# A change to a kernel

A Trainium2 kernel in raw Bass for eight cores. Each change is traced through the code before it is run; then its result is given, and at the end why.

## The inputs

From the reference program:

~~~python
kernel_name = 'mk_hybrid_d2_jaxref_1024_d737d4'
~~~

The reference program's inputs, by name, type and shape, before any split over the cores:

~~~text
L0_attn_a_x: float32 [8, 2048, 1024]
L0_attn_a_W_qkv: float32 [3072, 1024]
L0_attn_a_W_out: float32 [1024, 1024]
L0_attn_a_b_out: float32 [1024]
L0_attn_b_W_q: float32 [1024, 1024]
L0_attn_b_W_k: float32 [1024, 1024]
L0_attn_b_W_v: float32 [1024, 1024]
L0_attn_b_W_o: float32 [1024, 1024]
L0_attn_b_k_lod1: float32 [64, 2048]
L0_attn_b_v_lod1: float32 [64, 2048]
L0_attn_b_k_lod2: float32 [64, 2048]
L0_attn_b_v_lod2: float32 [64, 2048]
L0_ffn_w12: float32 [8, 2048, 1024]
L0_ffn_w3: float32 [8, 1024, 1024]
L0_ffn_shared_w1: float32 [4096, 1024]
L0_ffn_shared_w2: float32 [4096, 1024]
L0_ffn_shared_w3: float32 [1024, 4096]
L0_ffn_router_w: float32 [8, 1024]
L0_ffn_expert_bias: float32 [8]
L1_attn_a_W_DQ: float32 [1024, 32]
L1_attn_a_b_DQ: float32 [32]
L1_attn_a_W_UQ: float32 [32, 1024]
L1_attn_a_b_UQ: float32 [1024]
L1_attn_a_W_DKV: float32 [1024, 32]
L1_attn_a_b_DKV: float32 [32]
L1_attn_a_W_UK: float32 [32, 1024]
L1_attn_a_b_UK: float32 [1024]
L1_attn_a_W_UV: float32 [32, 1024]
L1_attn_a_b_UV: float32 [1024]
L1_attn_a_W_QR: float32 [32, 256]
L1_attn_a_b_QR: float32 [256]
L1_attn_a_W_KR: float32 [1024, 32]
L1_attn_a_b_KR: float32 [32]
L1_attn_a_W_O: float32 [1024, 1024]
L1_attn_a_b_O: float32 [1024]
L1_attn_b_Wq_w: float32 [1024, 1024]
L1_attn_b_Wq_b: float32 [1024]
L1_attn_b_Wk_w: float32 [1024, 1024]
L1_attn_b_Wk_b: float32 [1024]
L1_attn_b_Wv_w: float32 [1024, 1024]
L1_attn_b_Wv_b: float32 [1024]
L1_attn_b_Wo_w: float32 [1024, 1024]
L1_attn_b_Wo_b: float32 [1024]
L1_ffn_ln_gamma: float32 [1024]
L1_ffn_ln_beta: float32 [1024]
L1_ffn_mu: float32 [1024, 16, 16]
L1_ffn_scale: float32 [1]
L1_ffn_w1: float32 [16, 1024, 256]
L1_ffn_b1: float32 [16, 256]
L1_ffn_w2: float32 [16, 256, 1024]
L1_ffn_b2: float32 [16, 1024]
~~~

## The kernel

This version passes the check below. Parts that the changes do not touch are left out, as marked.

~~~python
import numpy as np
import ml_dtypes
from contextlib import ExitStack, contextmanager
import concourse.bass as bass
import concourse.mybir as mybir
from concourse.bass_utils import run_bass_kernel_spmd
F32 = mybir.dt.float32
BF16 = mybir.dt.bfloat16
AF = mybir.ActivationFunctionType
ALU = mybir.AluOpType
AX = mybir.AxisListType
BF = ml_dtypes.bfloat16
D = 1024
N = 2048
NT = N // 128
DC = D // 128
# ... lines 17 to 40 left out
        for half in range(2):
# ... lines 42 to 145 left out
class P:
# ... lines 147 to 160 left out
    def put(self, eng, fn, inc, wait):
        w = []
        for it in wait:
            if it is None:
                continue
            self.sem(it[0])
            if self.passed[eng].get(it[0], 0) >= it[1]:
                continue
            self.passed[eng][it[0]] = it[1]
            w = [x for x in w if x[0] != it[0]] + [it]
        tok = None
        if inc:
            self.sem(inc)
            self.cnt[inc] += 16 if inc.startswith("D") else 1
            tok = (inc, self.cnt[inc])
        self.q[eng].append((fn, inc, w))
        return tok
    def mm(self, fn, wait=(), inc=True):
        return self.put("tensor", fn, "pe" if inc else None, wait)
    def ve(self, fn, wait=()):
        return self.put("vector", fn, "dve", wait)
    def sc(self, fn, wait=()):
        return self.put("scalar", fn, "act", wait)
    def po(self, fn, wait=()):
        return self.put("gpsimd", fn, "gp", wait)
    def _emit(self, eng, fn, inc, wait):
# ... lines 187 to 192 left out
        return self.put(eng, fn, inc, w + list(wait or []))
# ... lines 194 to 203 left out
    def dwait(self, tok, eng=None):
# ... lines 205 to 207 left out
    def mmgroup(self, entries):
        last = None
        nn = len(entries)
        for i, (fn, w) in enumerate(entries):
            last = self.t(lambda e, fn=fn, i=i: fn(e, i == 0, i == nn - 1), wait=w)
# ... lines 213 to 215 left out
        tok = None
# ... lines 217 to 220 left out
    def bar(self, engines=("tensor", "vector", "scalar", "gpsimd")):
        waits = [(s, cc) for s, cc in self.cnt.items() if cc > 0]
        for en in engines:
            self.put(en, None, None, waits)
# ... lines 225 to 228 left out
    def flush(self, blk):
        for en in ENGINES:
# ... lines 231 to 233 left out
            def runner(e, items=items):
                for fn, inc, waits in items:
                    ahead = waits if fn is None else waits[:-1]
# ... lines 237 to 258 left out
def _sbt(nc, name, shape, dt):
    _UNIQ[0] += 1
    return nc.sbuf_tensor(f"{name}_{_UNIQ[0]}", shape, dt)
def _pst(nc, name, shape, dt):
    _UNIQ[0] += 1
    return nc.psum_tensor(f"{name}_{_UNIQ[0]}", shape, dt)
def make_ctx(nc, es, p, W, io_names):
    c = Ctx()
    c.nc, c.es, c.p, c.W = nc, es, p, W
    c.hbm = {}
    for name, arr in W.items():
        dt = BF16 if arr.dtype == BF else F32
        c.hbm[name] = nc.dram_tensor(name, list(arr.shape), dt, kind="ExternalInput").ap()
    for name, shape, kind in io_names:
        c.hbm[name] = nc.dram_tensor(name, shape, F32, kind=kind).ap()
    sb = lambda nm, sh, dt=F32: es.enter_context(_sbt(nc, "S_" + nm, sh, dt))
    c.sb = sb
    c.xT = [sb(f"xT{i}", [128, N]) for i in range(DC)]
    c.yT = [sb(f"yT{i}", [128, N], BF16) for i in range(DC)]
    c.ident = sb("ident", [128, 128], BF16)
# ... lines 279 to 285 stand in the diff
    c.epscol = sb("epscol", [128, 1])
    return c
def load_consts(c):
    p = c.p
    p.v(lambda e: e.memset(c.epscol[:], 1e-5))
    p.v(lambda e: e.memset(c.ones_bf[:], 1.0))
    tok = p.dma(lambda e: e.dma_start(
        out=c.tri[:], in_=c.hbm["mask_step"][:, STEP_OFF:STEP_OFF + 128]))
    for nm, dst in (("ident_bf", c.ident), ("ones_col_bf", c.ones_col_bf),
                    ("ones_row_bf", c.ones_row_bf)):
        tok = p.dma(lambda e, nm=nm, dst=dst: e.dma_start(out=dst[:], in_=c.hbm[nm]))
# ... lines 297 to 301 left out
        self.free = []
def ln_bufs(c, E, double=False):
    L = Ctx()
    L.xb = [E(_sbt(c.nc, f"nxb{i}", [128, 512], BF16)) for i in range(4)]
    L.sq = [E(_sbt(c.nc, f"nsq{i}", [128, 512], BF16)) for i in range(4)]
# ... lines 307 to 323 left out
def ln_stats(c, L, nb, bsum, bsq, xtok):
    p = c.p
    sl = slice(512 * nb, 512 * (nb + 1))
    for i in range(DC):
# ... lines 328 to 331 left out
        sq = p.sc(lambda e, r=r, i=i: e.activation(L.sq[r][:], c.xT[i][:, sl], AF.Square),
# ... lines 333 to 339 left out
        last = (L.xbfree[r], L.sqfree[r])
# ... lines 341 to 346 left out
    bsum.free = [mean]
    bsq.free = [var]
# ... lines 349 to 359 left out
def ln_norm(c, L, nb, stats, ytok, gcol=None, bcol=None, gtok=()):
    p = c.p
    mean, rs = stats
    sl = slice(512 * nb, 512 * (nb + 1))
# ... lines 364 to 382 left out
def load_wide(c, name, dst, col0, cols, sem, wait=()):
    src = c.hbm[name].rearrange("(i p) c -> p i c", p=128)
    tok = None
    for h in range(2):
        tok = c.p.put("gpsimd", lambda e, h=h: e.dma_start(
            out=dst[:, 4 * h:4 * h + 4, :], in_=src[:, 4 * h:4 * h + 4, col0:col0 + cols]),
            sem, wait)
    return tok
def emit_attn(c, cfg):
# ... lines 392 to 394 left out
    with scope(c) as ses:
        E = ses.enter_context
        vt = E(_sbt(nc, "avt", [128, NT, 1024], BF16))
        kt_ = [E(_sbt(nc, f"akt{i}", [128, N], BF16)) for i in range(2)]
        wqk = [[E(_sbt(nc, f"awqk{i}{j}", [128, DC, 128], BF16)) for j in range(2)]
               for i in range(2)]
# ... lines 401 to 403 left out
        nb_mx = E(_sbt(nc, "anbm", [128, 8], F32))
        nb_t = E(_sbt(nc, "anbt", [128, 8], F32))
        nbias = [E(_sbt(nc, f"anb{i}", [128, 1], F32)) for i in range(2)]
        qa = [E(_sbt(nc, f"aqa{i}", [128, N], BF16)) for i in range(4)]
        ps = E(_pst(nc, "aps", [128, 8 * 512], F32))
        bank = [Bank(ps[:, 512 * i:512 * (i + 1)]) for i in range(8)]
# ... lines 410 to 416 left out
        w_t = {}
        def load_qk(pr, wait=()):
            w_t[pr] = [load_wide(c, cfg["w" + k], wqk[pr % 2][j], cfg[k + "off"] + 128 * pr,
                                 128, f"Dw{k}{pr % 2}", wait) for j, k in enumerate("qk")]
# ... lines 421 to 423 left out
        for j, nm in enumerate(("bq_col", "bk_col", "bout_col")):
# ... lines 425 to 429 left out
        ytok = {}
        v_t = {}
        qk_t = {}
        rot = [0]
        proj_banks = [bank[i] for i in (0, 1, 2, 3)]
        def nxt(banks):
            rot[0] += 1
            return banks[rot[0] % len(banks)]
        def v_tile(nt, b, h):
            yt = ytok[nt // 4]
            tok = p.group([lambda e, st, sp, i=i: e.matmul(
                b.ap, c.yT[i][:, 128 * nt:128 * (nt + 1)],
                wvo[:, i, 512 * h:512 * h + 512], start=st, stop=sp) for i in range(DC)],
                b.free + [yt[-1], wv_t[h]])
            dst = vt[:, nt, 512 * h:512 * h + 512]
            if bv[0] is None:
                ev = p.ve(lambda e: e.tensor_copy(dst, b.ap), [tok])
            else:
                ev = p.ve(lambda e: e.tensor_tensor(
                    dst, b.ap, bv[0][:, 512 * h:512 * h + 512], ALU.add), [tok, bv[1]])
            b.free = [ev]
            v_t[nt] = ev
            return tok
        def qk_block(pr, j, nb, b, wait=()):
            sl = slice(512 * nb, 512 * (nb + 1))
            w = wqk[pr % 2][j]
            for i in range(DC):
                tok = p.mm(lambda e, i=i: e.matmul(
                    b.ap, w[:, i, :], c.yT[i][:, sl], start=(i == 0), stop=(i == DC - 1)),
                    b.free + [ytok[nb][-1], w_t[pr][j]] if i == 0 else (), inc=(i == DC - 1))
                if i < DC - 1:
                    yield
            dst = qa[pr] if j == 0 else kt_[pr % 2]
            s = scale if j == 0 else 1.0
            if cfg.get("bq_col"):
                ev = p.ve(lambda e: e.tensor_scalar(
                    dst[:, sl], b.ap, bcols[:, 8 * j + pr:8 * j + pr + 1], s,
                    ALU.add, ALU.mult), [tok] + b_t + list(wait))
            else:
                ev = p.ve(lambda e: e.tensor_scalar_mul(dst[:, sl], b.ap, s),
                          [tok] + list(wait))
            b.free = [ev]
            qk_t[(pr, j, nb)] = ev
            qk_t[(pr, "mm")] = tok
            yield
        nb_free = [None]
        nb_tok = {}
        exp_last = {}
# ... lines 478 to 532 left out
        pt = [E(_sbt(nc, f"apt{i}", [128, 2, 512], BF16)) for i in range(3)]
# ... lines 534 to 540 left out
        fb = [bank[6], bank[7]]
        for _ in norm_bound(0, fb):
            pass
        wo_t = p.put("gpsimd", lambda e: e.dma_start(
            out=wvo[:, 0:4, :], in_=c.hbm[cfg["wo"]].rearrange("(i p) c -> p i c", p=128)[:, 0:4, :]),
            "Dwo", [wv_last])
        wo_t = p.put("gpsimd", lambda e: e.dma_start(
            out=wvo[:, 4:8, :], in_=c.hbm[cfg["wo"]].rearrange("(i p) c -> p i c", p=128)[:, 4:8, :]),
            "Dwo", [wv_last])
        ao_t = {}
        def outproj(qb):
            sl = slice(512 * qb, 512 * (qb + 1))
            for oc in range(DC):
                b = nxt(fb)
                for i in range(DC):
                    tok = p.mm(lambda e, i=i, oc=oc, b=b: e.matmul(
                        b.ap, wvo[:, i, 128 * oc:128 * (oc + 1)], qa[i][:, sl],
                        start=(i == 0), stop=(i == DC - 1)),
                        b.free + [ao_t[(7, qb)], wo_t] if i == 0 else (), inc=(i == DC - 1))
                    if i < DC - 1:
                        yield
                b.free = [p.ve(lambda e, oc=oc, b=b: e.scalar_tensor_tensor(
                    c.xT[oc][:, sl], b.ap, bcols[:, 16 + oc:17 + oc], c.xT[oc][:, sl],
                    ALU.add, ALU.add), [tok] + b_t + xadd)]
                yield
        def next_pair(pr, kfree):
            for j in range(2):
                for nb in range(4):
                    yield from qk_block(pr, j, nb, nxt(fb),
                                        ln_done + ([kfree] if j == 1 else []))
            if pr + 1 < 8:
                load_qk(pr + 1, [qk_t[(pr - 1, "mm")]])
            yield from norm_bound(pr, fb)
        steps = []
        for pr in range(8):
# ... lines 576 to 579 left out
        per_pair = len(steps) // 8
        fill = []
        def run_fill(n):
            while n > 0 and fill:
                try:
                    next(fill[0])
                    n -= 1
                except StopIteration:
                    fill.pop(0)
        exps = {}
        avs = {}
        s_last = {}
# ... lines 592 to 660 left out
    dt = lambda n, s, d: nc.dram_tensor(n, s, d, kind="Internal").ap()
    c.mw = [dt(f"mwbf{u}", [1024, 4096], BF16) for u in range(6)]
    c.ytok = dt("mytok", [N, 1024], BF16)
# ... lines 664 to 667 left out
def moe_cast(c, n, wait=()):
    for _ in range(n):
# ... lines 670 to 674 left out
        c.mw_t = c.p.put("gpsimd", lambda e, u=u, rows=rows: e.dma_start(
            out=c.mw[u][rows, :], in_=c.hbm["moe_u"][u, rows, :]), "Dmc", wait)
def emit_moe(c):
# ... lines 678 to 680 left out
    with scope(c) as ses:
        E = ses.enter_context
# ... lines 683 to 693 left out
        pair = E(_sbt(nc, "mpair", [128, 2, NT, 2], F32))
        ps = E(_pst(nc, "mps", [128, 8 * 512], F32))
        bank = [Bank(ps[:, 512 * i:512 * (i + 1)]) for i in range(8)]
        rot = [0]
        def nxt(banks):
            rot[0] += 1
            return banks[rot[0] % len(banks)]
        s12_t, s3_t = {}, {}
        def load_s12(k, wait=()):
            if k < 32:
                s12_t[k] = p.put("gpsimd", lambda e: e.dma_start(
                    out=sw12[k % 3][:], in_=c.hbm["moe_sw12_p"][k]), f"Dms{k % 3}", wait)
        def load_s3(u, wait=()):
            if u < 8:
                s3_t[u] = p.put("gpsimd", lambda e: e.dma_start(
                    out=sw3[u % 2][:], in_=c.hbm["moe_sw3_p"][u]), f"Dmt{u % 2}", wait)
# ... lines 710 to 715 left out
        for nm, dst in (("m_ltri", tri), ("m_idf", idf), ("m_tokid", tokid)):
            cst = p.put("sync", lambda e, nm=nm, dst=dst: e.dma_start(
                out=dst[:], in_=c.hbm[nm]), "Dmq", ())
        with scope(c) as les:
# ... lines 720 to 775 left out
            V = lambda fn, w=(): p.ve(fn, w)
# ... lines 777 to 796 left out
            mt = V(lambda e: e.tensor_tensor(mk[:], gt[:], eq[:], ALU.add), [a])
# ... lines 798 to 939 left out
        def routed():
# ... lines 941 to 947 left out
            def turn(src, dst, wait, wfree):
# ... lines 949 to 1044 left out
        for _ in range(26):
# ... lines 1046 to 1053 left out
        for x in collect():
            for _ in range(2):
                next(sh, 0)
        for _ in sh:
            pass
        p.barall()
def emit_l0b(c):
    p, nc = c.p, c.nc
    SC = 1.0 / 8.0
    with scope(c) as ses:
        E = ses.enter_context
        qa = [E(_sbt(nc, f"bqa{i}", [128, N], BF16)) for i in range(8)]
        vt = [E(_sbt(nc, f"bvt{i}", [128, NT, 256], BF16)) for i in range(2)]
        kt_ = [E(_sbt(nc, f"bkt{i}", [128, N], BF16)) for i in range(2)]
        wbuf = E(_sbt(nc, "bwb", [128, 8192], BF16))
        lent6, lent7 = c.xT[6][:].bitcast(BF16), c.xT[7][:].bitcast(BF16)
        cos2, sin2 = lent6[:, 0:N], lent6[:, N:2 * N]
# ... lines 1071 to 1076 stand in the diff
        k1sb = E(_sbt(nc, "bk1", [128, 64], BF16))
        nb_mx = E(_sbt(nc, "bnbm", [128, 8], F32))
        nb_t = E(_sbt(nc, "bnbt", [128, 8], F32))
        nbias = [E(_sbt(nc, f"bnb{i}", [128, 2], F32)) for i in range(2)]
        ps = E(_pst(nc, "bps", [128, 8 * 512], F32))
        bank = [Bank(ps[:, 512 * i:512 * (i + 1)]) for i in range(8)]
        fb = [bank[6], bank[7]]
        wqk = [[wbuf[:, 1024 * (2 * i + j):1024 * (2 * i + j + 1)].rearrange(
# ... lines 1085 to 1087 left out
        wo = wbuf[:].rearrange("p (i x) -> p i x", i=DC)
        w_t = {}
        wv_t = {}
        def load_qk(pr, wait=()):
            w_t[pr] = [p.put("gpsimd", lambda e, j=j, k=k: e.dma_start(
                out=wqk[pr % 2][j], in_=c.hbm[f"l0b_w{k}_p"][pr]), f"Dw{k}{pr % 2}", wait)
                for j, k in enumerate("qk")]
        def load_v(g, wait=()):
            wv_t[g] = p.put("gpsimd", lambda e: e.dma_start(
# ... lines 1097 to 1105 stand in the diff
        p.dma(lambda e: e.dma_start(out=edge[:], in_=c.hbm["l0b_edge"]))
        c_t = p.dma(lambda e: e.dma_start(out=eb2[:], in_=c.hbm["l0b_e128"]))
        ytok = {}
        rot = [0]
        def nxt(banks):
            rot[0] += 1
            return banks[rot[0] % len(banks)]
        v_t = {}
        v_mm = {}
        qk_t = {}
        nb_tok = {}
        exp_last = {}
# ... lines 1118 to 1137 stand in the diff
                if nb < 4:
                    st = ln_stats(c, L, nb, bank[4 + 2 * (nb % 2)], bank[5 + 2 * (nb % 2)],
                                  None)
                    ytok[nb] = []
# ... lines 1142 to 1149 stand in the diff
            rope_t = p.put("gpsimd", lambda e: e.dma_start(out=sin2, in_=c.hbm["rope_sin2"]),
# ... lines 1151 to 1231 stand in the diff
                    ro = 64 * h
                    tok = p.mm(lambda e, g=g, ro=ro, b=b: e.matmul(
                        b.ap[ro:ro + 64, 0:64], kl2[ro:ro + 64, 64 * g:64 * (g + 1)],
# ... lines 1235 to 1248 stand in the diff
                        ro = 64 * h
                        tok = p.mm(lambda e, q=q, nt=nt, h=h, ro=ro, bs=bs: e.matmul(
                            bs[h].ap[:, 64 * q:64 * (q + 1)],
                            qa[pr][ro:ro + 64, 128 * nt:128 * (nt + 1)],
# ... lines 1253 to 1260 stand in the diff
                    for q in range(8):
                        mx = p.ve(lambda e, q=q, h=h, v3=v3: e.max(t8[h][:, q, :], v3[:, q, :]),
                                  [tok, t8_free[h]])
                    ge = p.ve(lambda e, h=h, v3=v3: e.tensor_tensor(
# ... lines 1265 to 1278 stand in the diff
                        tok = p.mm(lambda e, q=q, tv=tv: e.transpose(
                            tv[:, 128 * q:128 * (q + 1)],
# ... lines 1281 to 1311 stand in the diff
        m_t = {}
        m_free = {}
        mk = [0]
        def edge_mask(pr, qb, j):
            r = mk[0] % 6
            k = mk[0]
# ... lines 1318 to 1324 stand in the diff
                tok = p.mm(lambda e, h=h, ro=ro: e.matmul(
                    bs[h].ap[:, 0:128], eb2[ro:ro + 64, 128 * kt:128 * (kt + 1)],
                    selT[pr % 2][ro:ro + 64, q0:q0 + 128], start=True, stop=True),
                    w, inc=(h == 1))
                w = ()
            for h in range(2):
                m = p.ve(lambda e, h=h: e.tensor_tensor(
                    mring[r][:, h, :], bs[h].ap[:, 0:128], edge[:], ALU.max),
# ... lines 1333 to 1378 stand in the diff
                tl = [(kt, "sel", 0) for kt in range(max(0, 4 * qb - 4))]
                tl += [(4 * qb - 4 + j, "edge", j) for j in range(4)] if qb else []
                tl += [(4 * qb + j, "diag", j) for j in range(4)]
                for idx, (kt, kind, j) in enumerate(tl):
                    steps.append((pr, qb, kt, kind, j, idx == 0, idx == len(tl) - 1))
        per_pair = len(steps) // 8
        exps = {}
        avs = {}
        fin = [None]
        def score_step(t):
# ... lines 1389 to 1395 stand in the diff
                tok = p.mm(lambda e, h=h, ro=ro: e.matmul(
                    sb2[:, h, q0:512], kt_[pr % 2][ro:ro + 64, 128 * kt:128 * (kt + 1)],
                    qa[pr][ro:ro + 64, 512 * qb + q0:512 * (qb + 1)],
                    start=True, stop=(kind == "diag")), w, inc=(h == 1 and kind == "diag"))
                w = ()
            if kind != "diag":
                w = [sel_t[(pr, qb // 2)], c_t]
                for h in range(2):
                    ro = 64 * h
                    tok = p.mm(lambda e, h=h, ro=ro: e.matmul(
                        sb2[:, h, :], eb2[ro:ro + 64, 128 * kt:128 * (kt + 1)],
                        selF[pr % 2][ro:ro + 64, 512 * qb:512 * (qb + 1)],
                        start=False, stop=True), w, inc=(h == 1))
                    w = ()
            s_last[pr] = tok
            col = 0 if kind == "diag" else 1
# ... lines 1412 to 1427 stand in the diff
                    pb[:, :, 128 * j:128 * j + 128], ALU.mult, ALU.mult), [ex, m])
                m_free[k] = ex
            exps[t] = ex
# ... lines 1431 to 1437 stand in the diff
                col = 128 * (pr % 2) + 64 * h
                p.mm(lambda e, h=h, col=col: e.matmul(
                    ob.ap[64 * h:64 * h + 64, q0:512], vt[g % 2][:, kt, col:col + 64],
                    pb[:, h, q0:512], start=first, stop=last), w, inc=False)
                w = ()
            w = sb_.free if first else ()
            for h in range(2):
                tok = p.mm(lambda e, h=h: e.matmul(
                    sb_.ap[64 * h:64 * h + 64, q0:512], c.ones_bf[:, 0:64],
                    pb[:, h, q0:512], start=first, stop=last), w, inc=(h == 1))
                w = ()
            avs[t] = tok
            av_last[pr] = tok
            if last:
                sl = slice(512 * qb, 512 * (qb + 1))
                c1 = p.ve(lambda e: e.tensor_copy(o_sb[:], ob.ap), [tok, fin[0]])
                l1 = p.sc(lambda e: e.activation(s_sb[:], sb_.ap, AF.Ln), [tok, fin[0]])
                ob.free, sb_.free = [c1], [l1]
                l2 = p.sc(lambda e: e.activation(s_sb[:], s_sb[:], AF.Exp, scale=-1.0), [l1])
# ... lines 1457 to 1487 stand in the diff
    SC = float(1.0 / np.sqrt(160.0))
    with scope(c) as ses:
        E = ses.enter_context
        wc = E(_sbt(nc, "lwc", [128, DC, 96], BF16))
# ... lines 1492 to 1499 left out
        wo = E(_sbt(nc, "lwo", [128, DC, 1024], BF16))
# ... lines 1501 to 1505 left out
        qa = [E(_sbt(nc, f"lqa{i}", [128, 4, 512], BF16)) for i in range(2)]
        pt = [E(_sbt(nc, f"lpt{i}", [128, 2, 512], BF16)) for i in range(4)]
# ... lines 1508 to 1517 left out
        bank = [Bank(ps[:, 512 * i:512 * (i + 1)]) for i in range(8)]
        def cast_in(dst, name, sem):
            return p.put("gpsimd", lambda e: e.dma_start(out=dst, in_=c.hbm[name]), sem, ())
# ... lines 1521 to 1524 left out
        wo_t = cast_in(wo[:], "l1a_wo_p", "Dl2")
# ... lines 1526 to 1533 left out
        def nxt(banks):
            rot[0] += 1
            return banks[rot[0] % len(banks)]
        fb = [bank[6], bank[7]]
        sq_free = [None]
        def norm_max(src, rows, out, banks, wait):
            sq = p.ve(lambda e: e.tensor_mul(sqk[0:rows, :], src, src), wait + [sq_free[0]])
# ... lines 1541 to 1550 left out
        v_t = []
        with scope(c) as les:
            L = ln_bufs(c, les.enter_context)
            ytok = {}
            def latents(nb):
# ... lines 1556 to 1568 left out
                for j in range(4):
                    kt = 4 * nb + j
# ... lines 1571 to 1578 left out
            for nb in range(5):
                if nb < 4:
                    st = ln_stats(c, L, nb, bank[4 + 2 * (nb % 2)], bank[5 + 2 * (nb % 2)],
# ... lines 1582 to 1668 left out
        def outproj(qb):
            sl = slice(512 * qb, 512 * (qb + 1))
            for oc in range(DC):
                b = nxt(fb)
                w = b.free + [ol_t[(qb, 0)], ol_t[(qb, 1)], ow_t[0]]
                for g in range(2):
                    mm = p.mm(lambda e, g=g, oc=oc, b=b: e.matmul(
                        b.ap, wuvo[g][:, 128 * oc:128 * (oc + 1)], ol[qb % 2][g][:],
                        start=(g == 0), stop=(g == 1)), w, inc=(g == 1))
                    w = ()
                b.free = [p.ve(lambda e, oc=oc, b=b: e.scalar_tensor_tensor(
                    c.xT[oc][:, sl], b.ap, bout[:, oc:oc + 1], c.xT[oc][:, sl],
                    ALU.add, ALU.add), [mm])]
                ol_free[qb] = mm
                yield
# ... lines 1684 to 1687 left out
        for _ in prep(0):
            pass
        fill = []
        def run_fill(n):
            while n > 0 and fill:
                try:
                    next(fill[0])
                    n -= 1
                except StopIteration:
                    fill.pop(0)
        steps = [(u, kt) for u in range(8) for kt in range(NT)]
        exps = {}
        avs = {}
        fin = [None]
        def score_step(t, h2):
            u, kt = steps[t]
            sb2 = sps[h2]
            pb = pt[(2 * t + h2) % 4]
            w = s_free[h2] + [qa_t[u], k_t[kt // 4]]
            for j in range(2):
                mm = p.mm(lambda e, j=j: e.matmul(
                    sb2[:, j, :], ka[:, 128 * kt:128 * (kt + 1)],
                    qa[u % 2][:, 2 * h2 + j, :], start=True, stop=True), w, inc=(j == 1))
                w = ()
            s_done[u] = mm
            exps[(t, h2)] = p.sc(lambda e: e.activation(
                pb[:], sb2, AF.Exp, bias=nbias[u % 2][:, 0:1]),
                [mm, nb_t[u], avs.get(t - 2)])
            s_free[h2] = [exps[(t, h2)]]
            e_done[u] = exps[(t, h2)]
# ... lines 1718 to 1760 left out
        E = ses.enter_context
# ... lines 1762 to 1779 left out
        bank = [Bank(ps[:, 512 * i:512 * (i + 1)]) for i in range(8)]
        mu_t = p.put("gpsimd", lambda e: e.dma_start(out=mub[:], in_=c.hbm["sm_mu_p"]),
                     "Ds0", ())
        w_t = {}
# ... lines 1784 to 1791 left out
        for ex in range(RING):
            load_expert(ex)
        for nm, dst in (("sm_gamma_col", gcol[:]), ("sm_beta_col", bcol[:]),
                        ("sm_b1_p", b1[:])):
# ... lines 1796 to 1800 left out
        def nxt(banks):
            rot[0] += 1
            return banks[rot[0] % len(banks)]
# ... lines 1804 to 1929 left out
        b2 = E(_sbt(nc, "sb2", [128, 1024], F32))
# ... lines 1931 to 2032 left out
        for nb in range(4):
# ... lines 2034 to 2066 left out
def build_program(W, steps):
    nc = bass.Bass("TRN2", target_bir_lowering=False)
    with ExitStack() as es:
# ... lines 2070 to 2074 left out
        tok = None
# ... lines 2076 to 2083 left out
        tok = None
        for i in range(DC):
            tok = p.dma(lambda e, i=i: e.dma_start(
                out=c.hbm["xout"][128 * i:128 * (i + 1), :], in_=c.xT[i][:]),
                wait=[("dve", p.cnt.get("dve", 0)), ("act", p.cnt.get("act", 0))])
# ... lines 2089 to 2092 left out
    _ = (inputs["L0_attn_b_v_lod1"], inputs["L0_attn_b_k_lod2"],
         inputs["L0_attn_b_v_lod2"])
# ... lines 2095 to 2106 left out
~~~

## The check

Each version is built for the chip and then run in the instruction-level simulator with its race detector on. The run must end, and the outputs must be finite and agree with the reference within bounds. A version can fail by a data race, a semaphore race, a deadlock, NaN or inf, wrong values, a read of memory that it has not written, or a refusal by the build. The simulator fills memory that was never written with NaN and refuses most reads of bytes that still belong to an earlier tile. The race detector takes semaphore waits and drains, with what follows from them, as order. Queue order serves between TensorE's matmuls and transposes, except in the row-tile case below; on another engine it does not order a compute instruction's write after an earlier compute instruction's read, whatever the distance. It also counts as data races, when nothing orders them, two engines on one PSUM bank and 32-partition quadrant, reads included; two matmuls from different row tiles of one tiling mode into one bank and quadrant; and two Pool instructions in which different Q7 cores both read or both write the same 16 partitions, the cores being counted from each operand's start partition. A wait on an engine's compute instruction covers its earlier compute instructions. Most reads of SBUF or PSUM bytes last written under another tensor's name are refused, padding included.

## Change 1, to the kernel above

~~~diff
--- before.py
+++ after.py
@@ -279,7 +279,7 @@
     c.ones_col_bf = sb("ones_col_bf", [128, 1], BF16)
     c.ones_row_bf = sb("ones_row_bf", [1, 128], BF16)
     c.ones_bf = sb("ones_bf", [128, 128], BF16)
-    c.spill = nc.dram_tensor("spill", [256, N], F32, kind="Internal").ap()
+    c.spill = nc.dram_tensor("spill", [384, N], F32, kind="Internal").ap()
     moe_hbm(c)
     c.tri = sb("tri", [128, 128], BF16)
     c.negb = sb("negb", [128, 2])
@@ -1071,6 +1071,10 @@
         kl2 = lent7[:, 0:N]
         selb = lent7[:, N:N + 1024].rearrange("p (q h t) -> p q h t", q=8, h=2)
         fmask = lent7[:, N + 1024:N + 2048].rearrange("p (n t) -> p n t", n=NT)
+        lent5 = c.xT[5][:].bitcast(BF16)
+        t1, t8 = c.xT[5][:, 0:512], [c.xT[5][:, 1024 + 64 * i:1088 + 64 * i].rearrange(
+            "p (a b) -> p a b", a=8) for i in range(2)]
+        hs, sqb = lent5[:, 1024:1536], lent5[:, 1536:2048]
         eb2 = E(_sbt(nc, "beb", [128, N], BF16))
         pisb = E(_sbt(nc, "bpi", [128, 128], BF16))
         edge = E(_sbt(nc, "bedge", [128, 128], BF16))
@@ -1097,9 +1101,9 @@
                 out=wv[g % 2], in_=c.hbm["l0b_wv_p"][g]), f"Dwv{g % 2}", wait)
         load_v(0)
         load_qk(0)
-        for i in (6, 7):
+        for i in (5, 6, 7):
             spill_t = p.put("sync", lambda e, i=i: e.dma_start(
-                out=c.spill[128 * (i - 6):128 * (i - 5), :], in_=c.xT[i][:]), "Dsp", ())
+                out=c.spill[128 * (i - 5):128 * (i - 4), :], in_=c.xT[i][:]), "Dsp", ())
         load_qk(1)
         load_v(1)
         p.dma(lambda e: e.dma_start(out=pisb[:], in_=c.hbm["pi128T"]))
@@ -1118,20 +1122,53 @@
         sel_t = {}
         av_last = {}
         s_last = {}
-        def v_tile(g, nt, b):
-            for i in range(DC):
+        def take():
+            ok = [b for b in fb if not b.open]
+            if not ok:
+                return None
+            b = min(ok, key=lambda b: b.at)
+            b.open = turn[0]
+            return b
+        def give(b, free):
+            b.free = free
+            b.open = None
+            b.at = clock[0]
+        clock = [0.0]
+        turn = [None]
+        for b in fb:
+            b.open, b.at = None, 0.0
+        def v_evict(g, nt, b, tok):
+            ev = p.sc(lambda e: e.activation(vt[g % 2][:, nt, :], b.ap[:, 0:256], AF.Copy),
+                      [tok, av_last.get(2 * g - 3)])
+            v_t[g] = ev
+            v_mm[g] = tok
+            return [ev]
+        def v_mms(g, nt, b, parts):
+            for i in parts:
                 tok = p.mm(lambda e, i=i: e.matmul(
                     b.ap[:, 0:256], c.yT[i][:, 128 * nt:128 * (nt + 1)], wv[g % 2][:, i, :],
                     start=(i == 0), stop=(i == DC - 1)),
                     b.free + [ytok[nt // 4][-1], wv_t[g]] if i == 0 else (), inc=(i == DC - 1))
-                if i % 2 and i < DC - 1:
-                    yield 1
-            ev = p.sc(lambda e: e.activation(vt[g % 2][:, nt, :], b.ap[:, 0:256], AF.Copy),
-                      [tok, av_last.get(2 * g - 3)])
-            b.free = [ev]
-            v_t[g] = ev
-            v_mm[g] = tok
-            yield
+            return tok
+        def v_stream(g):
+            for nt in range(NT):
+                while nt >= NT // 2 and pair[0] < 2 * g - 1:
+                    yield None
+                while True:
+                    b = take()
+                    if b:
+                        break
+                    yield None
+                v_mms(g, nt, b, range(4))
+                yield 2, 0
+                tok = v_mms(g, nt, b, range(4, DC))
+                give(b, v_evict(g, nt, b, tok))
+                yield 2, 0
+            if g + 1 < 4:
+                load_v(g + 1, [v_mm[g - 1]])
+            v_done[g] = True
+        v_done = {0: True}
+        pair = [0]
         with scope(c) as les:
             L = ln_bufs(c, les.enter_context)
             for nb in range(5):
@@ -1142,8 +1179,8 @@
                     ln_norm(c, L, nb, st, ytok[nb])
                 if nb > 0:
                     for nt in range(4 * nb - 4, 4 * nb):
-                        for _ in v_tile(0, nt, nxt(bank[0:4])):
-                            pass
+                        b = nxt(bank[0:4])
+                        b.free = v_evict(0, nt, b, v_mms(0, nt, b, range(DC)))
             ln_done = list(L.done)
             p.put("gpsimd", lambda e: e.dma_start(out=cos2, in_=c.hbm["rope_cos2"]), "Dl0",
                   ln_done + [spill_t])
@@ -1151,81 +1188,129 @@
                            "Dl0", ())
             kl_t = p.put("gpsimd", lambda e: e.dma_start(out=kl2, in_=c.hbm["l0b_klod1gT2"]),
                          "Dl1", ())
-        pt = [E(_sbt(nc, f"bpt{i}", [128, 2, 512], BF16)) for i in range(3)]
+        pt = [E(_sbt(nc, f"bpt{i}", [128, 2, 512], BF16)) for i in range(4)]
         o_sb = E(_sbt(nc, "bosb", [128, 512], F32))
         s_sb = E(_sbt(nc, "bssb", [128, 512], F32))
         selF = [E(_sbt(nc, f"bsf{i}", [128, N], BF16)) for i in range(2)]
         selT = [E(_sbt(nc, f"bst{i}", [128, N], BF16)) for i in range(2)]
         mring = [E(_sbt(nc, f"bmr{i}", [128, 2, 128], BF16)) for i in range(6)]
-        t1 = E(_sbt(nc, "bt1", [128, 512], F32))
-        hs = E(_sbt(nc, "bhs", [128, 512], BF16))
-        t8 = [E(_sbt(nc, f"bt8{i}", [128, 8, 8], F32)) for i in range(2)]
         t8_free = [None, None]
         fm_t = p.put("sync", lambda e: e.dma_start(out=fmask, in_=c.hbm["l0b_touch"]),
                      "Dfm", ln_done + [spill_t])
         hs_free = [None]
         t1_free = [None]
-        def qk_block(pr, j, nb):
-            sl = slice(512 * nb, 512 * (nb + 1))
-            w = wqk[pr % 2][j]
-            b = nxt(fb)
-            for i in range(DC):
-                tok = p.mm(lambda e, i=i, b=b: e.matmul(
-                    b.ap, w[:, i, :], c.yT[i][:, sl], start=(i == 0), stop=(i == DC - 1)),
-                    b.free + [ytok[nb][-1], w_t[pr][j]] if i == 0 else (), inc=(i == DC - 1))
-                if i < DC - 1:
-                    yield 1
-            qk_t[(pr, "mm")] = tok
-            dst = qa[pr] if j == 0 else kt_[pr % 2]
-            s = SC if j == 0 else 1.0
-            e1 = p.ve(lambda e, b=b: e.scalar_tensor_tensor(
-                hs[:], b.ap, s, sin2[:, sl], ALU.mult, ALU.mult),
-                [tok, rope_t, hs_free[0]] + ln_done)
-            e2 = p.ve(lambda e, b=b: e.scalar_tensor_tensor(
-                t1[:], b.ap, s, cos2[:, sl], ALU.mult, ALU.mult), [t1_free[0]])
-            b.free = [e2]
-            yield
-            b = nxt(fb)
-            pm = p.mm(lambda e, b=b: e.matmul(b.ap, pisb[:], hs[:], start=True, stop=True),
-                      b.free + [e1, c_t])
-            hs_free[0] = pm
-            e3 = p.ve(lambda e, b=b: e.tensor_tensor(dst[:, sl], t1[:], b.ap, ALU.add),
-                      [pm, e2] + ([s_last.get(pr - 2)] if j == 1 else []))
-            b.free = [e3]
-            t1_free[0] = e3
-            qk_t[(pr, j, nb)] = e3
-            yield
-        def norm_bound(pr):
-            for j in range(2):
-                for nb in range(4):
+        sq_free = [None]
+        def project(pr):
+            order = [(j, nb) for j in (1, 0) for nb in range(4)]
+            e12 = {}
+            sq = {}
+            def norm(m, b):
+                jj, mb = order[m]
+                sq_free[0] = p.mm(lambda e: e.matmul(
+                    b.ap, c.ones_bf[:], sqb, start=True, stop=True), b.free + [sq[m]])
+                nm = p.ve(lambda e: e.tensor_reduce(
+                    nb_mx[:, 4 * jj + mb:4 * jj + mb + 1], b.ap, AX.X, ALU.max), [sq_free[0]])
+                give(b, [nm])
+                return nm
+            for n in range(len(order) + 1):
+                if n < 8:
+                    j, nb = order[n]
                     sl = slice(512 * nb, 512 * (nb + 1))
-                    src = qa[pr] if j == 0 else kt_[pr % 2]
-                    sq = p.sc(lambda e, src=src, sl=sl: e.activation(
-                        hs[:], src[:, sl], AF.Square), [qk_t[(pr, j, nb)], hs_free[0]])
-                    b = nxt(fb)
-                    hs_free[0] = p.mm(lambda e, b=b: e.matmul(
-                        b.ap, c.ones_bf[:], hs[:], start=True, stop=True), b.free + [sq])
-                    m = p.ve(lambda e, b=b, col=4 * j + nb: e.tensor_reduce(
-                        nb_mx[:, col:col + 1], b.ap, AX.X, ALU.max), [hs_free[0]])
-                    b.free = [m]
-                    yield
+                    w = wqk[pr % 2][j]
+                    while True:
+                        b = take()
+                        if b:
+                            break
+                        yield None
+                    for i in range(DC):
+                        tok = p.mm(lambda e, i=i, b=b, w=w, sl=sl: e.matmul(
+                            b.ap, w[:, i, :], c.yT[i][:, sl], start=(i == 0),
+                            stop=(i == DC - 1)),
+                            b.free + [ytok[nb][-1], w_t[pr][j]] if i == 0 else (),
+                            inc=(i == DC - 1))
+                        if i % 2 and i < DC - 1:
+                            yield 2, 0
+                        if i == 3 and n >= 2:
+                            while True:
+                                b2 = take()
+                                if b2:
+                                    break
+                                yield None
+                            norm(n - 2, b2)
+                    qk_t[(pr, "mm")] = tok
+                    yield 2, 0
+                if n >= 1:
+                    jj, mb = order[n - 1]
+                    while True:
+                        b2 = take()
+                        if b2:
+                            break
+                        yield None
+                    pm = p.mm(lambda e, b2=b2: e.matmul(b2.ap, pisb[:], hs, start=True,
+                                                        stop=True),
+                              b2.free + [e12[n - 1][0], c_t])
+                    hs_free[0] = pm
+                if n < 8:
+                    s = SC if j == 0 else 1.0
+                    e1 = p.ve(lambda e, b=b, s=s, sl=sl: e.scalar_tensor_tensor(
+                        hs, b.ap, s, sin2[:, sl], ALU.mult, ALU.mult),
+                        [tok, rope_t, hs_free[0]] + ln_done)
+                if n >= 1:
+                    dst = (qa[pr] if jj == 0 else kt_[pr % 2])[:, 512 * mb:512 * (mb + 1)]
+                    e3 = p.ve(lambda e, b2=b2, dst=dst: e.tensor_tensor(
+                        dst, t1, b2.ap, ALU.add),
+                        [pm, e12[n - 1][1]] + ([s_last.get(pr - 2)] if jj == 1 else []))
+                    give(b2, [e3])
+                    t1_free[0] = e3
+                    qk_t[(pr, jj, mb)] = e3
+                    sq[n - 1] = p.sc(lambda e, dst=dst: e.activation(sqb, dst, AF.Square),
+                                     [e3, sq_free[0]])
+                if n < 8:
+                    e2 = p.ve(lambda e, b=b, s=s, sl=sl: e.scalar_tensor_tensor(
+                        t1, b.ap, s, cos2[:, sl], ALU.mult, ALU.mult), [t1_free[0]])
+                    give(b, [e2])
+                    e12[n] = (e1, e2)
+                yield 1, (0 if n < 7 else 8)
+                if n == 7:
+                    while True:
+                        b = take()
+                        if b:
+                            break
+                        yield None
+                    norm(6, b)
+                    yield 1, 4
+            while True:
+                b = take()
+                if b:
+                    break
+                yield None
+            m = norm(7, b)
+            if pr + 1 < 8 and pr > 0:
+                load_qk(pr + 1, [qk_t[(pr - 1, "mm")]])
             m1 = p.ve(lambda e: e.tensor_reduce(nb_t[:, 0:1], nb_mx[:, 0:4], AX.X, ALU.max), [m])
             m2 = p.ve(lambda e: e.tensor_reduce(nb_t[:, 1:2], nb_mx[:, 4:8], AX.X, ALU.max), [m])
             m3 = p.ve(lambda e: e.tensor_mul(nb_t[:, 2:3], nb_t[:, 0:1], nb_t[:, 1:2]), [m2])
             l1 = p.sc(lambda e: e.activation(nb_t[:, 3:4], nb_t[:, 2:3], AF.Ln), [m3])
             l2 = p.sc(lambda e: e.activation(nb_t[:, 4:5], nb_t[:, 3:4], AF.Exp, scale=0.5),
                       [l1])
+            yield 0, 6
             p.ve(lambda e: e.tensor_scalar(
                 nbias[pr % 2][:, 0:1], nb_t[:, 4:5], -1.0, -2.0, ALU.mult, ALU.add),
                 [l2, exp_last.get(pr - 2)])
             nb_tok[pr] = p.ve(lambda e: e.tensor_scalar(
                 nbias[pr % 2][:, 1:2], nb_t[:, 4:5], -1.0, -130.0, ALU.mult, ALU.add))
-            yield
         k1_free = [None]
         sb_free = [None]
         def select(pr):
             kk = kt_[pr % 2]
-            b = nxt(fb)
+            while (pr, 1, 3) not in qk_t:
+                yield None
+            yield 0, 6
+            while True:
+                b = take()
+                if b:
+                    break
+                yield None
             w = b.free + [qk_t[(pr, 1, 3)], kl_t]
             for g in range(32):
                 for h in range(2):
@@ -1235,14 +1320,20 @@
                         kk[ro:ro + 64, :].rearrange("p (t g) -> p g t", g=32)[:, g, :],
                         start=(g == 0), stop=(g == 31)), w, inc=(g == 31 and h == 1))
                     w = ()
-                if g % 4 == 3 and g < 31:
-                    yield 1
+                if g % 8 == 7 and g < 31:
+                    yield 2, 0
             k1 = p.ve(lambda e, b=b: e.tensor_copy(k1sb[:], b.ap[:, 0:64]), [tok, k1_free[0]])
-            b.free = [k1]
-            yield
+            give(b, [k1])
+            while (pr, 0, 3) not in qk_t:
+                yield None
+            yield 2, 6
             for half in range(2):
-                bs = [nxt(fb), nxt(fb)]
-                w = bs[0].free + bs[1].free + [k1]
+                while True:
+                    if not (fb[0].open or fb[1].open):
+                        bs = [take(), take()]
+                        break
+                    yield None
+                w = bs[0].free + bs[1].free + [k1, qk_t[(pr, 0, 2 * half + 1)]]
                 for q in range(8):
                     nt = 8 * half + q
                     for h in range(2):
@@ -1253,8 +1344,6 @@
                             k1sb[ro:ro + 64, :], start=True, stop=True),
                             w, inc=(q == 7 and h == 1))
                         w = ()
-                    if q == 3:
-                        yield 1
                 k1_free[0] = tok
                 for h in range(2):
                     v3 = bs[h].ap.rearrange("p (q t) -> p q t", q=8)
@@ -1265,14 +1354,19 @@
                         selb[:, :, h, :], v3, t8[h][:, :, 7:8].broadcast_to([128, 8, 64]),
                         ALU.is_ge), [mx, sb_free[0]])
                     t8_free[h] = ge
-                    bs[h].free = [ge]
-                yield
+                    give(bs[h], [ge])
+                yield 2, 24
                 for kind, dst in ((0, selT[pr % 2]), (1, selF[pr % 2])):
                     if kind == 1:
                         ge = p.ve(lambda e, half=half: e.tensor_tensor(
                             selb, selb, fmask[:, 8 * half:8 * half + 8, :].unsqueeze(
                                 2).broadcast_to([128, 8, 2, 64]), ALU.max), [sb_free[0], fm_t])
-                    b = nxt(fb)
+                        yield 0, 10
+                    while True:
+                        b = take()
+                        if b:
+                            break
+                        yield None
                     tv = b.ap.bitcast(BF16)
                     w = b.free + [ge]
                     for q in range(8):
@@ -1281,31 +1375,14 @@
                             selb[:, q, :, :].rearrange("p h t -> p (h t)"), c.ident[:]),
                             w, inc=(q == 7))
                         w = ()
-                        if q == 3:
-                            yield 1
                     sb_free[0] = tok
                     ev = p.sc(lambda e, tv=tv, half=half, dst=dst: e.activation(
                         dst[:, 1024 * half:1024 * (half + 1)], tv, AF.Copy),
                         [tok, s_last.get(pr - 2)])
-                    b.free = [ev]
-                    sel_t[(pr, half)] = ev
-                    yield
-        def next_pair(pr):
-            for j in range(2):
-                for nb in range(4):
-                    yield from qk_block(pr, j, nb)
-            if pr + 1 < 8 and pr > 0:
-                load_qk(pr + 1, [qk_t[(pr - 1, "mm")]])
-            yield from norm_bound(pr)
-            yield from select(pr)
-            if pr % 2 == 0 and pr > 0:
-                g = pr // 2
-                for nt in range(NT):
-                    yield from v_tile(g, nt, nxt(fb))
-                if g + 1 < 4:
-                    load_v(g + 1, [v_mm[g - 1]])
-            ready[pr] = True
-        ready = {}
+                    give(b, [ev])
+                    if kind:
+                        sel_t[(pr, half)] = ev
+                    yield 2, (0 if kind else 4)
         wo_t = [None]
         back_t = [None]
         ao_t = {}
@@ -1318,7 +1395,7 @@
             mk[0] += 1
             kt = 4 * qb - 4 + j
             q0 = 512 * qb + 128 * j
-            bs = [nxt(fb), nxt(fb)]
+            bs = fb
             w = bs[0].free + bs[1].free + [sel_t[(pr, 0)], sel_t[(pr, 1)], c_t]
             for h in range(2):
                 ro = 64 * h
@@ -1333,46 +1410,68 @@
                     [tok, m_free.get(k - 6)])
                 bs[h].free = [m]
             m_t[(pr, qb, j)] = (m, r, k)
-            s_last[(pr, "edge")] = tok
-            yield
         def outproj(qb):
             sl = slice(512 * qb, 512 * (qb + 1))
+            yield 0, 8
             for oc in range(DC):
-                b = nxt(fb)
+                while True:
+                    b = take()
+                    if b:
+                        break
+                    yield None
                 for i in range(DC):
                     tok = p.mm(lambda e, i=i, oc=oc, b=b: e.matmul(
                         b.ap, wo[:, i, 128 * oc:128 * (oc + 1)], qa[i][:, sl],
                         start=(i == 0), stop=(i == DC - 1)),
                         b.free + [ao_t[(7, qb)], wo_t[0]] if i == 0 else (),
                         inc=(i == DC - 1))
-                    if i < DC - 1:
-                        yield 1
-                b.free = [p.ve(lambda e, oc=oc, b=b: e.tensor_tensor(
+                    if i % 2 and i < DC - 1:
+                        yield 2, 0
+                give(b, [p.ve(lambda e, oc=oc, b=b: e.tensor_tensor(
                     c.xT[oc][:, sl], c.xT[oc][:, sl], b.ap, ALU.add),
-                    [tok] + ([back_t[0]] if oc > 5 else []))]
-                yield
+                    [tok] + ([back_t[0]] if oc > 4 else []))])
+                yield 2, 0
         sps = [ps[:, 1024 * i:1024 * (i + 1)].rearrange("p (h x) -> p h x", h=2)
                for i in range(2)]
         s_free = [bank[0].free + bank[1].free, bank[2].free + bank[3].free]
         ob, sb_ = bank[4], bank[5]
-        for _ in next_pair(0):
-            pass
-        fill = []
-        urgent = []
-        held = [None]
+        streams = []
+        def add_stream(gen, first=False):
+            streams.insert(0 if first else len(streams), [gen, 0.0])
+        def piece(st):
+            turn[0] = st
+            try:
+                r = next(st[0])
+            except StopIteration:
+                streams.remove(st)
+                return 0
+            if r is None:
+                return None
+            clock[0] += r[0]
+            st[1] = clock[0] + r[1]
+            return r[0]
+        def one(force=False):
+            for st in list(streams):
+                if st[1] <= clock[0] or force:
+                    r = piece(st)
+                    if r is not None:
+                        return r
+            return None
         def run_fill(n):
-            while n > 0 and (fill or urgent):
-                if urgent and not held[0]:
-                    for _ in urgent.pop(0):
-                        n -= 1
-                    continue
-                if not fill:
-                    return
-                try:
-                    held[0] = next(fill[0])
-                    n -= 1
-                except StopIteration:
-                    fill.pop(0)
+            while n > 0:
+                r = one()
+                if r is None:
+                    break
+                n -= r
+            while fb[0].open or fb[1].open:
+                for b in fb:
+                    if b.open:
+                        piece(b.open)
+        add_stream(select(0))
+        add_stream(project(0))
+        while streams:
+            if one() is None:
+                one(True)
         steps = []
         for pr in range(8):
             for qb in range(4):
@@ -1389,7 +1488,7 @@
             pr, qb, kt, kind, j, first, last = steps[t]
             q0 = 128 * j if kind == "diag" else 0
             sb2 = sps[t % 2]
-            pb = pt[t % 3]
+            pb = pt[t % 4]
             w = s_free[t % 2] + [qk_t[(pr, 0, qb)], qk_t[(pr, 1, kt // 4)]]
             for h in range(2):
                 ro = 64 * h
@@ -1412,16 +1511,19 @@
             ex = p.sc(lambda e: e.activation(
                 pb[:, :, q0:512], sb2[:, :, q0:512], AF.Exp,
                 bias=nbias[pr % 2][:, col:col + 1]),
-                [tok, nb_tok[pr], avs.get(t - 3)] + ln_done)
+                [tok, nb_tok[pr], avs.get(t - 4)] + ln_done)
             s_free[t % 2] = [ex]
-            exp_last[pr] = ex
+            exp_last[pr] = exps[t] = ex
+        def weigh(t):
+            pr, qb, kt, kind, j, first, last = steps[t]
+            q0 = 128 * j if kind == "diag" else 0
+            pb = pt[t % 4]
+            ex = exps[t]
             if kind == "diag":
                 ex = p.ve(lambda e: e.tensor_mul(
                     pb[:, :, q0:q0 + 128], pb[:, :, q0:q0 + 128],
                     c.tri[:].unsqueeze(1).broadcast_to([128, 2, 128])), [ex])
             elif kind == "edge":
-                while (pr, qb, j) not in m_t:
-                    run_fill(1)
                 m, r, k = m_t[(pr, qb, j)]
                 ex = p.ve(lambda e: e.scalar_tensor_tensor(
                     pb[:, :, 128 * j:128 * j + 128], mring[r][:], 1.0 / 128.0,
@@ -1431,7 +1533,7 @@
         def av_step(t):
             pr, qb, kt, kind, j, first, last = steps[t]
             q0 = 128 * j if kind == "diag" else 0
-            pb = pt[t % 3]
+            pb = pt[t % 4]
             g = pr // 2
             w = [exps[t], v_t[g]] + (ob.free if first else [])
             for h in range(2):
@@ -1457,31 +1559,45 @@
                 fin[0] = ao_t[(pr, qb)] = p.ve(lambda e: e.tensor_mul(
                     qa[pr][:, sl], o_sb[:], s_sb[:]), [c1, l2])
                 if pr == 7:
-                    fill.append(outproj(qb))
-        for t in range(len(steps)):
-            pr, qb, kt, kind, j, first, last = steps[t]
-            if t % per_pair == 0:
-                while pr not in ready:
-                    run_fill(1)
-                if pr < 7:
-                    fill.append(next_pair(pr + 1))
-                else:
-                    wo_t[0] = p.put("gpsimd", lambda e: e.dma_start(
-                        out=wo, in_=c.hbm["l0b_wo_p"]), "Dwo",
-                        [qk_t[(7, "mm")], v_mm[3]])
-                    for i in (6, 7):
-                        back_t[0] = p.put("sync", lambda e, i=i: e.dma_start(
-                            out=c.xT[i][:], in_=c.spill[128 * (i - 6):128 * (i - 5), :]),
-                            "Dbk", [qk_t[(7, 1, 3)], sel_t[(7, 1)]])
-            ahead = steps[min(t + 4, len(steps) - 1)]
-            if ahead[3] == "edge":
-                urgent.append(edge_mask(ahead[0], ahead[1], ahead[4]))
-            score_step(t)
-            run_fill(4)
+                    add_stream(outproj(qb))
+        for t in range(0, len(steps) + 2, 2):
+            if t < len(steps):
+                pair[0] = pr = steps[t][0]
+                if t % per_pair == 0:
+                    while ((pr, 1) not in sel_t or pr not in nb_tok or pr // 2 not in v_done):
+                        if one() is None:
+                            one(True)
+                    if pr < 7:
+                        add_stream(project(pr + 1), True)
+                        add_stream(select(pr + 1), True)
+                    else:
+                        wo_t[0] = p.put("gpsimd", lambda e: e.dma_start(
+                            out=wo, in_=c.hbm["l0b_wo_p"]), "Dwo",
+                            [qk_t[(7, "mm")], v_mm[3]])
+                        for i in (5, 6, 7):
+                            back_t[0] = p.put("sync", lambda e, i=i: e.dma_start(
+                                out=c.xT[i][:], in_=c.spill[128 * (i - 5):128 * (i - 4), :]),
+                                "Dbk", [qk_t[(7, 1, 3)], qk_t[(7, 0, 3)], sel_t[(7, 1)],
+                                         sq_free[0]])
+                if t % per_pair == 2 and pr % 2 == 0 and pr < 6:
+                    add_stream(v_stream(pr // 2 + 1))
+                score_step(t)
+                score_step(t + 1)
             if t > 0:
+                weigh(t - 2)
+                weigh(t - 1)
+            for a in (t + 4, t + 5):
+                if a < len(steps) and steps[a][3] == "edge":
+                    edge_mask(steps[a][0], steps[a][1], steps[a][4])
+            clock[0] += 4
+            run_fill(8)
+            if t > 0:
+                av_step(t - 2)
                 av_step(t - 1)
-        av_step(len(steps) - 1)
-        run_fill(10 ** 6)
+                clock[0] += 4
+        while streams:
+            if one() is None:
+                one(True)
         p.barall()
 def emit_l1a(c):
     p, nc = c.p, c.nc
~~~

### Trace

1. The hunks, in order.
 - `c.spill` grows to 384 rows.
 - `t1`, `t8`, `hs` and a new `sqb` become views of `c.xT[5]`. The spill loop covers 5, 6, 7 on `Dsp`.
 - `take`/`give` with `b.open` and `b.at` hand out fb (banks 6, 7). `v_tile` is split into `v_mms`, `v_evict` and `v_stream`.
 - `pt` has four slots, and the old `t1`, `hs`, `t8` allocations go.
 - `qk_block` and `norm_bound` merge into `project`, keys (j=1) first. `select` becomes a stream.
 - `edge_mask` uses fb directly, at once. `outproj` waits on `back_t` from oc 5.
 - `run_fill` drives streams with a clock. `weigh` splits from `score_step`. The main loop goes two steps at a time. The restore covers 5, 6, 7.

2. Layout of the views in bytes per partition: `t1` 0–2047; `hs` bf16 1024:1536 = 2048–3071; `sqb` 3072–4095; `t8` at 4096–4351 and 4352–4607. They are disjoint, and all under the name of `xT[5]`. SBUF: 2048 + 1024 + 512 bytes go and one `pt` slot adds 2048, so space shrinks.

3. Is `xT[5]` overwritten before it is spilled or still being normalised? The first writer is `e1`, waiting on `[tok, rope_t, hs_free[0]] + ln_done`. `rope_t` is issued on the gpsimd queue behind the cos2 DMA, which waits on `ln_done + [spill_t]`. `spill_t` is the full total of three DMAs, 48, so no partial count passes. `t1`, `t8` and `sqb` are written later, after DVE holds that wait or through `e3`. The contents of `L.done` are left out.

4. Does the restore overtake a user of `xT[5]`? It waits on `qk_t[(7, 1, 3)], qk_t[(7, 0, 3)], sel_t[(7, 1)], sq_free[0]`. With keys first, (7,0,3) is the `e3` of n=8: it follows the last read of `t1`, and its `pm` the last read of `hs`. `sq_free[0]` is then norm(7), the last read of `sqb`, because `nb_tok` for 7 is required first. `sel_t[(7,1)]` follows the transposes, which follow `ge`, the last reader of `t8`; it also covers `kl2`, `selb` and `fmask`. The spill write precedes the restore read, since the sync queue waited for `spill_t` at `fm_t`. `back_t` is the third token, and oc > 4 waits on it.

5. `project` by hand. n=0: eight matmuls, `e1`, `e2`, give. n=1: `pm` reads `hs` after `e12[0][0]`; `e1` waits for that `pm`; `e3` reads `t1` after `e12[0][1]`; `sq[0]` waits `e3`; `e2` waits `t1_free` = `e3`. n=2, at i=3: norm(0) reads `sqb`, and `sq[1]` at the end waits `sq_free` = norm(0). n=7: norm(5) inside, norm(6) after. n=8: `pm`, `e3`, `sq[7]` after norm(6). Then norm(7). Each single buffer has its wait. `nb_mx` columns 4·jj+mb fill both halves, and `m` is the last reduce, covering earlier DVE work. `nb_mx` rewrites in the next pair pass through `e3` → `sq` → matmul → reduce, behind the old `m1`, `m2`. Loop variables are bound as defaults or are arguments of `norm`, so late evaluation is harmless.

6. `kt_[pr%2]` waits `s_last.get(pr - 2)` for jj=1. All scores of pr−2 are emitted before `project(pr)` starts in pair pr−1. `selT` is now guarded by `s_last` instead of the edge token; edge matmuls of a pair precede its last diagonal score on TensorE, where the Trainium skill says matmuls complete in program order. That closes.

7. Four `pt` slots: at t, `score_step(t)` and `(t+1)` run before `av_step(t-2)` and `(t-1)`; `avs` of t−4 and t−3 exist. Edge masks: per pair the steps are 0–3 diag; 4–7 edge, 8–11 diag; 12–15 sel, 16–19 edge, 20–23 diag; 24–31 sel, 32–35 edge, 36–39 diag: 40 steps. The mask for step 4 is issued at t=0 and step 4 is weighed at t=6. `m_free.get(k - 6)` is at most step t−1, already weighed. `mring` holds.

8. `v_stream(g)` starts at `t % per_pair == 2` of pair 2g−2; the last `av_step` of pair 2g−3 was emitted one iteration earlier, so `av_last.get(2 * g - 3)` is final. `load_v(g + 1, [v_mm[g - 1]])` matches the slot's last reader. The `wo` load waits for the last projection and `v_mm[3]`.

9. Is a bank open when `edge_mask` takes fb unasked? `run_fill` ends by closing both. But at `t % per_pair == 0` the readiness loop calls `one()` and the mask for step 4 follows without a close. A `v_stream` holding half a tile would then have its bits cleared by `start=True`. Does that loop run with a `v_stream` runnable, that is on entry to an odd pair?

10. Pair 0, iterations of two steps. Each of iterations 0–4 runs one project block: 8 units, and the close adds 1. Block 4 sets (1,1,3); in iteration 5 `select` does its k1 work. Block 7 ends in iteration 7 at clock c. Iteration 8: norm(6) at c+8, a v tile, the last `pm` at c+14, `select` delayed to 22. Iteration 9: half 0 at 24, delay to 50; v tiles 1, 2. Iteration 10: v tiles 3, 4; project ends. Iteration 11 at 58: selT transposes, then the `ge` delay to 74. Iteration 12 at 76: selF transposes, half 1, delay to 104; v pauses at nt=8. Iterations 13 and 14 idle (92, 100). Iteration 15 at 108: transposes; 16 at 118: delay to 128; 18 at 134: `sel_t[(1, 1)]`. There are 20 iterations, so the readiness loop does not turn on entry to pair 1. Pairs 2 and 4 run alike.

11. Entry to an even pair demands `pr // 2` in `v_done`, so no v tile can be open. Pair 6 has no v work and its idle clock is slower: `select(7)` still lacks half 1 at iteration 19, so the loop turns for pr=7. Only `select(7)` is left then, and it gives its bank before setting `sel_t`. The suspicion closes by count, with one spare iteration.

12. Can bank holding stall emission? `project` may hold one bank and need another held by v or `select`, but those go on without a second bank; `select` takes both only when none is open and gives both before its yield. Every wait names a token already emitted, so no cycle between queues arises.

13. PSUM order: `edge_mask` waits both `free` lists and writes h into fb[h]; `select` sends each row half to its own bank in the score stage, and to separate quadrants in k1. Every `give` names the last reader. No row-tile clash appears.

14. Weighing: buffers, banks and tokens close. The riskiest access is `edge_mask` writing fb at a pair's first iteration, closed by `while fb[0].open or fb[1].open:` together with the count of step 10; next is the restore of `xT[5]`, closed by the four tokens of step 4. Forecast: it should pass; the remaining doubt is the unseen `L.done` and the narrow margin of step 10.

Verdict before the run: it passes the check (chance of passing: 82 in 100).

### Result

The version passed the check. It also gave the right result on a Trainium2 chip.

## Why change 1 passed

A near version failed with a data race:

~~~text
RaceCondition: Single-core race (core 0)
READ(S_xT7_8) without proper synchronization with prior op WRITE(S_xT7_8) that updates Dbk to 48, but this READ only waited on Dbk >= 0. The prior op is SDMA packets on HWDGE queue of SP (qSPDynamicHW) engines 0,1,2,3,4,5,6,7,8,9,10,11,12,13,14,15 (#86 on engine 0).
Prior Instruction I-21964 :  SP DMACopy out=[dt.float32@S_xT7_8_set:[[2048, 128], [1, 2048]]] in=[dt.float32@spill_set+524288:[[2048, 128], [1, 2048]]] queue=qSPDynamicHW mode=Copy oob_is_err=True cce_op=AluOpType.bypass single_packet=False ant_dge_precooked=True  update:S[Dbk]+=16
[cut]
~~~

From that version to this one (the hunks that bear on the fault; 11 others are left out):

~~~diff
--- before.py
+++ after.py
@@ -1361,5 +1381,6 @@
                         [tok, s_last.get(pr - 2)])
                     give(b, [ev])
-                    sel_t[(pr, half)] = ev
+                    if kind:
+                        sel_t[(pr, half)] = ev
                     yield 2, (0 if kind else 4)
         wo_t = [None]
~~~

The easiest place to break is the return of `c.xT[7]` from `c.spill` before pair 7. `selb` and `fmask` are views of that buffer, and `select(7)` reads them until its last selF transposes. The restore waits on `sel_t[(7, 1)]`, so that token must belong to the last evict.

`if kind:` before `sel_t[(pr, half)] = ev` ensures this. For half 1 the entry now appears only after the selF evict, which waits for the transposes of `selb`. Those wait for the `ge` that reads `fmask`. The readiness loop tests `(pr, 1) not in sel_t`, so the restore is also emitted after those readers.

The near version set the entry at kind 0 too. The loop could then end with selF still to come: the restore waited on the selT evict, and the later `ge` and transposes read `S_xT7_8` with no wait on `Dbk`. The message shows this: the write takes `Dbk` to 48, the third restore, and the read waited on `Dbk >= 0`. It does not name the reader; a `ge` or transpose of `select(7)` is likely, since `outproj` waits on `back_t`. The code fixes the wait; the rule, that a read needs a wait on the DMA's completion, is in the message and the Trainium skill's DMA page.

The trace in hindsight. The forecast was right. Step 4 decided it: `sel_t[(7,1)]` does cover `kl2`, `selb` and `fmask`, but the step never names `if kind:`, the line that makes this so. Step 14 ranked the fb banks above the restore, while the near failure lay in the restore.

Step 6 is false on one point: the evict into `selT` waits on `s_last.get(pr - 2)` in both versions, an unchanged line of the diff, and no printed line reads the removed `s_last[(pr, "edge")]`. Its conclusion stands. 

Recounted: 48 on `Dsp`, the view bytes, 40 steps per pair, and the clocks 24, 50, 58, 76, 104, 118, 134 of step 10 all hold. In step 11, by count (not run), half 1 is scored at iteration 16 and selT emitted at 19, so only selF is missing on entry to pair 7, just the gap that `if kind:` covers.

Step 3 left `L.done` open, its lines being left out; the clean run shows no race there.

To carry over. When a buffer is lent out and restored behind a token kept in a dictionary, check that the entry is first set by the last reader's stage. This matters most where the same entry also tells the emitter that it may issue the restore.
